# A change to a kernel

A Trainium2 kernel in Tile for eight cores. Each change is traced through the code before it is run; then its result is given, and at the end why.

## The inputs

From the reference program:

~~~python
kernel_name = 'mk_prb_d1_jaxref_r4_55c6e7'
~~~

The reference program's inputs, by name, type and shape, before any split over the cores:

~~~text
L0_attn_hidden_states: bfloat16 [4, 2048, 256]
L0_attn_Wq: bfloat16 [256, 256]
L0_attn_Wk: bfloat16 [256, 256]
L0_attn_Wv: bfloat16 [256, 256]
L0_attn_conv_q: bfloat16 [256, 4]
L0_attn_conv_k: bfloat16 [256, 4]
L0_attn_conv_v: bfloat16 [256, 4]
L0_attn_W_init: bfloat16 [1, 16, 16, 16]
L0_attn_ln_gamma: bfloat16 [16]
L0_attn_ln_beta: bfloat16 [16]
L0_attn_Wg: bfloat16 [256, 256]
L0_attn_Wo: bfloat16 [256, 256]
L0_ffn_Wr: bfloat16 [256, 16]
L0_ffn_br: bfloat16 [16]
L0_ffn_W1: bfloat16 [16, 256, 256]
L0_ffn_b1: bfloat16 [16, 256]
L0_ffn_g1: bfloat16 [16, 256]
L0_ffn_be1: bfloat16 [16, 256]
L0_ffn_W2: bfloat16 [16, 256, 256]
L0_ffn_b2: bfloat16 [16, 256]
~~~

## The kernel

This version passes the check below. Parts that the changes do not touch are left out, as marked.

~~~python
import numpy as np
import ml_dtypes
import concourse.bass as bass
import concourse.tile as tile
from concourse import mybir
BF = mybir.dt.bfloat16
F = mybir.dt.float32
F16 = mybir.dt.float16
U16 = mybir.dt.uint16
U32 = mybir.dt.uint32
I32 = mybir.dt.int32
ACT = mybir.ActivationFunctionType
ALU = mybir.AluOpType
AX = mybir.AxisListType
NT = 8
NTOK = 1024
E = 16
CAP = 192
HI = CAP // 16
NS = E * CAP
HS = CAP // 2
def input_shard_spec():
    return {}
def _consts():
    p = np.arange(128)
    ident = np.eye(128)
# ... lines 27 to 32 left out
    iota = np.tile(np.arange(16)[None, :], (128, 1))
    iotah = np.tile(np.arange(E * HI)[None, :], (128, 1))
# ... lines 35 to 43 left out
def kernel(tc, ins, outs):
    nc = tc.nc
    V, S, G, T, SY = nc.vector, nc.scalar, nc.gpsimd, nc.tensor, nc.sync
    g = lambda n: ins["L0_" + n]
    x_all = g("attn_hidden_states").rearrange("b l d -> (b l) d")
    pid = nc.partition_id()
# ... lines 50 to 61 left out
    ):
        def ps(name, tag, dt=F):
            n = 512 if dt == F else 1024
            return PS.tile([128, n], dt, name=name, tag=tag, bufs={"x": 4, "f": 3, "st": 1}[tag])
        xt = P.tile([128, NT, 256], BF, name="xt")
        xr = x_all.rearrange("(r t p) d -> p r t d", r=8, p=128)
        for i in range(4):
            SY.dma_start(out=xt[:, 2 * i:2 * i + 2], in_=xr[:, bass.ds(pid, 1), 2 * i:2 * i + 2, :].rearrange("p r t d -> p (r t) d"))
        xh = P.tile([3, 256], BF, name="xh")
        xr2 = x_all.rearrange("(r l) d -> r l d", r=8)
        SY.dma_start(out=xh[:], in_=xr2[bass.ds((pid + 7) % 8, 1), 1021:1024, :].rearrange("r l d -> (r l) d"))
        flag = P.tile([128, 1], F, name="flag")
        SY.dma_start(out=flag[:], in_=fl_d[bass.ds(pid, 1)].rearrange("r p o -> (r p) o"))
        w1m = P.tile([128, 4, 256], BF, name="w1m")
        SY.dma_start(out=w1m[:], in_=g("ffn_W1")[bass.ds(pid * 2, 2)].rearrange("e (k p) h -> p (e k) h", p=128))
        cbt = P.tile([128, cb.shape[1]], BF, name="cbt")
        S.dma_start(out=cbt[:], in_=cb_d[:])
        C = {}
# ... lines 80 to 83 left out
        cft = P.tile([128, cf.shape[1]], F, name="cft")
# ... lines 85 to 88 left out
        ident = C["ident"]
# ... lines 90 to 92 left out
        for n in "kvq":
            cvw[n] = P.tile([128, 2, 4], BF, name="cvw" + n)
        for n in ("k", "v", "q", "g", "o"):
            wnat[n] = P.tile([128, 2, 256], BF, name="wn_" + n)
        wr = P.tile([128, 2, 16], BF, name="wr")
        brb = P.tile([128, 16], BF, name="brb")
        S.dma_start(out=cvw["k"][:], in_=g("attn_conv_k").rearrange("(c p) j -> p c j", p=128))
        S.dma_start(out=wnat["k"][:], in_=g("attn_Wk").rearrange("(c p) i -> p c i", p=128))
        S.dma_start(out=wr[:], in_=g("ffn_Wr").rearrange("(c p) e -> p c e", p=128))
        S.dma_start(out=cft[:], in_=cf_d[:])
        SY.dma_start(out=brb[:], in_=g("ffn_br")[:].partition_broadcast(128))
        for n in ("v", "q"):
            SY.dma_start(out=wnat[n][:], in_=g("attn_W" + n).rearrange("(c p) i -> p c i", p=128))
            SY.dma_start(out=cvw[n][:], in_=g("attn_conv_" + n).rearrange("(c p) j -> p c j", p=128))
        b1r = P.tile([16, 256], BF, name="b1r")
        SY.dma_start(out=b1r[:], in_=g("ffn_b1")[:, :])
        gbr = P.tile([32, 256], BF, name="gbr")
        SY.dma_start(out=gbr[0:16, :], in_=g("ffn_g1")[:, :])
        SY.dma_start(out=gbr[16:32, :], in_=g("ffn_be1")[:, :])
        for n in ("g", "o"):
            SY.dma_start(out=wnat[n][:], in_=g("attn_W" + n).rearrange("(c p) i -> p c i", p=128))
        w0c = P.tile([128, 2, 16], BF, name="w0c")
        SY.dma_start(out=w0c[:], in_=g("attn_W_init").rearrange("o (c h) d v -> (o h d) c v", c=2))
        gb16 = P.tile([16, 2], BF, name="gb16")
        SY.dma_start(out=gb16[:, 0:1], in_=g("attn_ln_gamma").rearrange("(d o) -> d o", o=1))
        SY.dma_start(out=gb16[:, 1:2], in_=g("attn_ln_beta").rearrange("(d o) -> d o", o=1))
        b2r = P.tile([128, 256], BF, name="b2r")
        b1c = P.tile([128, 256], BF, name="b1c")
        id32 = P.tile([128, E * HI], F16, name="id32")
        G.memset(b2r[:], 0.0)
        G.memset(b1c[:], 0.0)
        G.memset(id32[:], 0.0)
        SY.dma_start(out=b2r[0:16, :], in_=g("ffn_b2")[:, :])
        w2 = P.tile([128, E, 2, 256], BF, name="w2")
        for e in range(0, E, 4):
            SY.dma_start(out=w2[:, e:e + 4], in_=g("ffn_W2")[e:e + 4].rearrange("e (k p) h -> p e k h", p=128))
        diag = {}
        for n in "kvq":
            cvf[n] = P.tile([128, 2, 4], F, name="cvf" + n)
            G.tensor_copy(cvf[n][:], cvw[n][:])
            G.tensor_scalar(cvf[n][:, :, 3], cvf[n][:, :, 3], 1.0, None, op0=ALU.add)
            diag[n] = P.tile([128, 2, 4, 128], BF, name="diag" + n)
            for c in range(2):
                for j in range(4):
                    G.tensor_scalar(diag[n][:, c, j], ident, cvf[n][:, c, j:j + 1], None, op0=ALU.mult)
        def rsqrt_ops(out, v, iters=2, tag="rs"):
            shp = list(v.shape)
            ti = W.tile(shp, I32, name="rs_i", tag=tag + "i", bufs=2)
            y = W.tile(shp, F, name="rs_y", tag=tag + "y", bufs=2)
            a = W.tile(shp, F, name="rs_a", tag=tag + "a", bufs=2)
# ... lines 143 to 150 left out
        def braid(*lists):
            n = max(len(l) for l in lists)
            for i in range(n):
                for l in lists:
                    if i < len(l):
                        l[i]()
        out_r = outs[0].rearrange("b l d -> (b l) d").rearrange("(r t p) d -> p r t d", r=8, p=128)
        ET = mybir.EngineType
        with tc.manual_schedule(engines={ET.PE, ET.Activation, ET.DVE}):
            st = P.tile([128, NT, 6], F, name="st")
            mv = P.tile([128, NT, 2], F, name="mv")
            ve = P.tile([128, NT], F, name="ve")
            rs = P.tile([128, NT], F, name="rs")
            xn = P.tile([128, NT, 256], BF, name="xn", tag="sq")
            xrT = P.tile([128, NT, 2, 128], BF, name="xrT", tag="xo")
            xnT = P.tile([128, 1032, 2], BF, name="xnT")
# ... lines 167 to 170 left out
            sth = P.tile([3, 6], F, name="sth")
            mvh = P.tile([3, 2], F, name="mvh")
            veh = P.tile([3, 1], F, name="veh")
            rsh = P.tile([3, 1], F, name="rsh")
            xnh = P.tile([3, 256], BF, name="xnh")
# ... lines 176 to 190 left out
            def wtrans(n):
                pt = ps("ptw", "x", BF)
                for a in range(2):
                    for b in range(2):
                        T.transpose(pt[:, a * 256 + b * 128:a * 256 + (b + 1) * 128], wnat[n][:, b, a * 128:(a + 1) * 128], ident)
                wT[n] = P.tile([128, 2, 256], BF, name="wT_" + n)
                S.activation(wT[n][:].rearrange("p a o -> p (a o)"), pt[:, 0:512], ACT.Copy)
# ... lines 198 to 224 left out
            for n in "kvq":
                act[n] = P.tile([128, 2, NTOK], BF, name=n + "T")
                pre[n] = P.tile([128, 2, 1028], BF, name="pre" + n, tag="pre", bufs=2)
            def proj_halo(n):
                ph = ps("ph", "x")
                for oc in range(2):
                    for ic in range(2):
                        T.matmul(ph[:, oc * 4:oc * 4 + 3], lhsT=wT[n][:, ic, oc * 128:(oc + 1) * 128], rhs=xnT[:, 0:3, ic], start=(ic == 0), stop=(ic == 1))
                S.activation(pre[n][:, :, 0:3], ph[:, 0:8].rearrange("p (c q) -> p c q", c=2)[:, :, 0:3], ACT.Copy)
            def proj(n, oc, hf):
                pp = ps("pp", "x")
                for ic in range(2):
                    T.matmul(pp[:], lhsT=wT[n][:, ic, oc * 128:(oc + 1) * 128], rhs=xnT[:, 3 + hf * 512:3 + (hf + 1) * 512, ic], start=(ic == 0), stop=(ic == 1))
                S.activation(pre[n][:, oc, 3 + hf * 512:3 + (hf + 1) * 512], pp[:], ACT.Copy)
            def conv(n, oc, hf):
                pc = ps("pc", "x")
                for j in range(4):
                    T.matmul(pc[:], lhsT=diag[n][:, oc, j], rhs=pre[n][:, oc, hf * 512 + j:hf * 512 + j + 512], start=(j == 0), stop=(j == 3))
                S.activation(act[n][:, oc, hf * 512:(hf + 1) * 512], pc[:], ACT.Silu)
# ... lines 244 to 247 left out
            wsum = P.tile([128, 16], F, name="wsum")
            V.tensor_copy(wsum[:], pl[:, 128:144])
            L = P.tile([128, NT, 16], F, name="L")
# ... lines 251 to 255 left out
            mx = P.tile([128, NT, 8], F, name="mx")
            mi = P.tile([128, NT, 8], U32, name="mi")
# ... lines 258 to 261 left out
            idxf = P.tile([128, 2, NT], F, name="idxf")
            V.tensor_copy(idxf[:].rearrange("p k t -> p t k"), mi[:, :, 0:2])
            ex = P.tile([128, NT, 16], F, name="ex")
            e2 = P.tile([128, NT], F, name="e2")
            V.tensor_tensor(ex[:], L[:], mx[:, :, 0:1].to_broadcast(b3), op=ALU.subtract)
            V.tensor_tensor(e2[:], mx[:, :, 1], mx[:, :, 0], op=ALU.subtract)
            oh = P.tile([128, 2 * NT, 16], BF, name="oh")
# ... lines 269 to 271 left out
            M = P.tile([128, NT, 16], BF, name="M")
            V.tensor_tensor(M[:], oh[:, 0:NT], oh[:, NT:2 * NT], op=ALU.add)
            S.activation(ex[:], ex[:], ACT.Exp)
            S.activation(e2[:], e2[:], ACT.Exp)
            pr = ps("pr", "f")
            T.matmul(pr[:, 0:128], lhsT=C["tri"], rhs=M[:].rearrange("p t e -> p (t e)"), start=True, stop=True)
            for i in range(NT - 1):
                T.matmul(pr[:, (i + 1) * 16:128].rearrange("p (t e) -> p t e", e=16), lhsT=C["ones"], rhs=M[:, i:i + 1, :].to_broadcast([128, NT - 1 - i, 16]), start=False, stop=True, skip_group_check=True)
            w1c = P.tile([128, 8, 4, 256], BF, name="w1c", tag="w1c")
            w1s = P.tile([128, 4], F, name="w1s")
            w1x = P.tile([128, 4, 256], BF, name="w1x")
            V.tensor_reduce(out=w1s[:], in_=w1m[:], op=ALU.add, axis=AX.X)
            b1s = P.tile([16, 1], F, name="b1s")
            V.tensor_reduce(out=b1s[:], in_=b1r[:], op=ALU.add, axis=AX.X)
            V.tensor_scalar(w1s[:], w1s[:], 1.0 / 256, None, op0=ALU.mult)
            rk4 = P.tile([128, 2, 128], F, name="rk4")
            V.tensor_tensor(rk4[:], oh[:].rearrange("p (k t) e -> p k (t e)", k=2), pr[:, 0:128].unsqueeze(1).to_broadcast([128, 2, 128]), op=ALU.mult)
            V.tensor_scalar(w1x[:, 0], w1m[:, 0], w1s[:, 0:1], None, op0=ALU.subtract)
            rank = P.tile([128, 16], F, name="rank")
            V.tensor_reduce(out=rank[:], in_=rk4[:].rearrange("p k (t e) -> p (k t) e", e=16), op=ALU.add, axis=AX.X)
            V.tensor_scalar(w1x[:, 1], w1m[:, 1], w1s[:, 1:2], None, op0=ALU.subtract)
            valid = P.tile([128, 16], F, name="valid")
            slot = P.tile([128, 16], F, name="slot")
            si = P.tile([128, 3, 16], I32, name="si")
# ... lines 296 to 301 left out
            sume = P.tile([128, NT], F, name="sume")
# ... lines 303 to 305 left out
            den = P.tile([128, NT], F, name="den")
            V.tensor_scalar(den[:], e2[:], 1.0, None, op0=ALU.add)
            V.tensor_scalar(sume[:], sume[:], 1e-9, None, op0=ALU.mult)
            lhf = P.tile([128, 2, 16], F, name="lhf")
            V.tensor_copy(lhf[:], si[:, 1:3])
            V.tensor_tensor(den[:], den[:], sume[:], op=ALU.max)
            wk = P.tile([128, 2, NT], F, name="wk")
            ohl = P.tile([128, 16, 16], BF, name="ohl")
            V.tensor_tensor(ohl[:], C["iota"].unsqueeze(1).to_broadcast(b4), lhf[:, 0].unsqueeze(2).to_broadcast(b4), op=ALU.is_equal)
            V.reciprocal(wk[:, 0], den[:])
            X = P.tile([128, 16, E * HI], BF, name="X", tag="xu")
            for kt in range(16):
                (G if kt % 4 == 3 else V).tensor_scalar(X[:, kt], C["iotah"], lhf[:, 1, kt:kt + 1], None, op0=ALU.is_equal)
                if kt == 1:
                    V.tensor_tensor(wk[:, 1], wk[:, 0], e2[:], op=ALU.mult)
            ohlt = P.tile([128, 16, 32], F16, name="ohlt")
            V.tensor_tensor(ohlt[:, :, 0:16].rearrange("p (k t) l -> p k t l", k=2), ohl[:].rearrange("p (k t) l -> p k t l", k=2), C["tokid"].unsqueeze(1).unsqueeze(3).to_broadcast([128, 2, NT, 16]), op=ALU.mult)
            V.tensor_tensor(ohlt[:, :, 16:32], ohl[:], wk[:].rearrange("p k t -> p (k t)").unsqueeze(2).to_broadcast(b4), op=ALU.mult)
            Y = P.tile([128, 16, 8], F, name="Y")
            V.tensor_tensor(Y[:], C["bm"].unsqueeze(1).to_broadcast([128, 16, 8]), slot[:].unsqueeze(2).to_broadcast([128, 16, 8]), op=ALU.mult)
            V.tensor_scalar(b1s[:], b1s[:], 1.0 / 256, None, op0=ALU.mult)
            V.tensor_scalar(b1c[0:16, :], b1r[:], b1s[:, 0:1], None, op0=ALU.subtract)
            with tc.collective(replica_groups=[list(range(8))], shared_outs=[w1c[:]], sems=1) as cc:
                cc.remote_dma_broadcast_einops(w1c[:].rearrange("p r a h -> p r (a h)"), w1x[:].rearrange("p a h -> p (a h)"), remote_sem=cc.sems[0], repeat="R p f -> S p R f")
                cc.wait_inc(cc.sems[0], 16, acquire=[w1c[:]])
            w1v = w1c[:].rearrange("p r (e k) h -> p (r e) k h", e=2)
            proj_halo("v")
            for q in quads:
# ... lines 334 to 336 left out
            sq["k"] = P.tile([128, 2, NTOK], BF, name="sqk", tag="sq", bufs=1)
# ... lines 338 to 345 left out
            sidx = P.tile([128, 130], U16, name="sidx")
# ... lines 347 to 353 left out
            idx = P.tile([128, E * HI], U16, name="idx")
# ... lines 355 to 358 left out
            xg = P.tile([128, NS, 2], BF, name="xg", tag="xy")
            xn32 = xnT[:].rearrange("p q c -> p (q c)").bitcast(U32)
            xg32 = xg[:].rearrange("p q c -> p (q c)").bitcast(U32)
            for gi in range(4):
                G.indirect_copy(xg32[:, gi * 768:(gi + 1) * 768], xn32[:, 3:3 + NTOK], idx[:, gi * 48:(gi + 1) * 48], True)
            pgt = ps("pgt", "f", BF)
            for c in range(2):
                T.transpose(pgt[:, c * 32:(c + 1) * 32], gbr[:, c * 128:(c + 1) * 128], ident[0:32, 0:32])
            gbt = P.tile([128, 2, 32], F, name="gbt")
            V.tensor_copy(gbt[:].rearrange("p c e -> p (c e)"), pgt[:, 0:64])
            ssq = {}
            def ssq_sum(n):
                psq = ps("psq", "f")
                for t in range(NT):
                    for c in range(2):
                        T.matmul(psq[:, t * 16 + c * 8:t * 16 + c * 8 + 8], lhsT=sq[n][:, c, t * 128:(t + 1) * 128], rhs=C["headsel"], start=True, stop=True)
                ssq[n] = P.tile([128, 128], F, name="ssq" + n)
                V.tensor_scalar(ssq[n][:], psq[:, 0:128], 1e-12, None, op0=ALU.add)
            ssq_sum("k")
            rk = P.tile([128, 128], F, name="rk")
# ... lines 379 to 381 left out
            w0s = P.tile([128, 2], F, name="w0s")
            w0f = P.tile([128, 2, 16], F, name="w0f")
            w0b = P.tile([128, 2, 128], BF, name="w0b")
# ... lines 385 to 389 left out
            wb = P.tile([128, E * HI, 16], BF, name="wb")
            def wbcast(lo):
                pw = ps("pw", "f")
                for j in range(2):
                    T.matmul(pw[:, j * 192:(j + 1) * 192], lhsT=ident[:, 16 + lo + j:17 + lo + j].to_broadcast([128, 128]), rhs=id32[:], start=True, stop=True)
                S.activation(wb[:, :, lo:lo + 2].rearrange("p h l -> p l h"), pw[:, 0:384].rearrange("p (l h) -> p l h", l=2), ACT.Copy)
            ktok = P.tile([128, NT, 256], BF, name="ktok")
            vtok = P.tile([128, NT, 256], BF, name="vtok")
# ... lines 398 to 413 left out
            um = P.tile([128, 256], BF, name="um")
            V.tensor_copy(um[:], pu[:, 0:256])
            uall = P.tile([128, 8, 256], BF, name="uall", tag="xu")
            with tc.collective(replica_groups=[list(range(8))], shared_outs=[uall[:]], sems=1) as cc:
                cc.remote_dma_broadcast_einops(uall[:], um[:], remote_sem=cc.sems[0], repeat="R p f -> S p R f")
                cc.wait_inc(cc.sems[0], 16, acquire=[uall[:]])
            sq["q"] = P.tile([128, 2, NTOK], BF, name="sqq", tag="sq", bufs=1)
            for c in range(2):
                G.tensor_tensor(sq["q"][:, c], act["q"][:, c], act["q"][:, c], op=ALU.mult)
            kT, qT = act["k"], act["q"]
            qp = P.tile([128, 2, 2, NTOK], BF, name="qp")
# ... lines 425 to 427 left out
            upar = P.tile([128, 256], BF, name="upar")
            sb0 = P.tile([128, 2, 128], BF, name="sb0")
            def get_sb0():
                V.tensor_scalar(upar[:], uall[:, bass.ds((pid // 2) * 2, 1), :].rearrange("p r f -> p (r f)"), flag[:, 0:1], None, op0=ALU.mult)
                V.tensor_tensor(sb0[:], upar[:].rearrange("p (c f) -> p c f", c=2), C["blk"].unsqueeze(1).to_broadcast([128, 2, 128]), op=ALU.mult)
                V.tensor_tensor(sb0[:], sb0[:], w0b[:], op=ALU.add)
            gbc = P.tile([128, 2], F, name="gbc")
            wog = P.tile([128, 2, 256], BF, name="wog")
            wob = P.tile([128, 2, 256], BF, name="wob")
            Mb = P.tile([128, 2, 256], BF, name="Mb")
            def late_weights():
                wtrans("g")
                wtrans("o")
                pgb = ps("pgb", "x")
                T.matmul(pgb[:, 0:2], lhsT=C["rep16"][0:16, :], rhs=gb16[:], start=True, stop=True)
                V.tensor_copy(gbc[:], pgb[:, 0:2])
                V.tensor_scalar(wog[:], wT["o"][:], gbc[:, 0:1], None, op0=ALU.mult)
                V.tensor_scalar(wob[:], wT["o"][:], gbc[:, 1:2], None, op0=ALU.mult)
            def late_m():
                pM = ps("pM", "x")
                for a in range(2):
                    for c in range(2):
                        T.matmul(pM[:, a * 256:(a + 1) * 256], lhsT=wnat["g"][:, c, a * 128:(a + 1) * 128], rhs=wob[:, c, :], start=(c == 0), stop=(c == 1))
                S.activation(Mb[:].rearrange("p a o -> p (a o)"), pM[:], ACT.Copy)
            yT = P.tile([128, NS + 8, 2], BF, name="yT")
            G.memset(yT[:, NS:NS + 8, :], 0.0)
            NP = E // 2
            hb, hsq, rr, rb, hn, gt, psv = {}, {}, {}, {}, {}, {}, {}
            def f_h(p):
                hb[p] = W.tile([128, 2, 2, CAP], BF, name="hb", bufs=4)
                hsq[p] = W.tile([128, 2, 2, CAP], BF, name="hsq", bufs=2)
                for j in range(2):
                    e = 2 * p + j
                    ph_ = ps("psh", "f")
                    for co in range(2):
                        dst = ph_[:, co * CAP:(co + 1) * CAP]
                        for k in range(2):
                            T.matmul(dst, lhsT=w1v[:, e, k, co * 128:(co + 1) * 128], rhs=xg[:, e * CAP:(e + 1) * CAP, k], start=(k == 0), stop=False)
                        T.matmul(dst, lhsT=b1c[:, co * 128:(co + 1) * 128], rhs=ident[:, e:e + 1].to_broadcast([128, CAP]), start=False, stop=True)
                    S.activation(hb[p][:, j].rearrange("p c s -> p (c s)"), ph_[:, 0:2 * CAP], ACT.Copy)
                    G.tensor_tensor(hsq[p][:, j], hb[p][:, j], hb[p][:, j], op=ALU.mult)
            def f_var(p):
                psv = ps("psv", "f")
                for j in range(2):
                    for s in range(2):
                        for co in range(2):
                            T.matmul(psv[0:HS, j * 2 + s:j * 2 + s + 1], lhsT=hsq[p][:, j, co, s * HS:(s + 1) * HS], rhs=C["inv"], start=(co == 0), stop=(co == 1))
                var = W.tile([HS, 4], F, name="var", bufs=2)
                rr[p] = W.tile([HS, 4], BF, name="rr", bufs=2)
                return [lambda: V.tensor_scalar(var[:], psv[0:HS, 0:4], 1e-5, None, op0=ALU.add)] + rsqrt_ops(rr[p][:], var[:], 2, tag="rsf")
            def f_rb(p):
                prr = ps("prr", "f")
                for j in range(4):
                    T.matmul(prr[:, j * HS:(j + 1) * HS], lhsT=rr[p][:, j:j + 1].to_broadcast([HS, 128]), rhs=ident[0:HS, 0:HS], start=True, stop=True)
                rb[p] = W.tile([128, 2, CAP], BF, name="rb", bufs=2)
                S.activation(rb[p][:].rearrange("p e s -> p (e s)"), prr[:, 0:2 * CAP], ACT.Copy)
            def f_hn(p):
                hn[p] = W.tile([128, 2, 2, CAP], BF, name="hn", bufs=3)
                V.tensor_tensor(hn[p][:], hb[p][:], rb[p][:].unsqueeze(2).to_broadcast([128, 2, 2, CAP]), op=ALU.mult)
                for j in range(2):
                    e = 2 * p + j
                    for co in range(2):
                        G.tensor_scalar(hn[p][:, j, co], hn[p][:, j, co], gbt[:, co, e:e + 1], gbt[:, co, 16 + e:17 + e], op0=ALU.mult, op1=ALU.add)
            def f_gelu(p):
                gt[p] = W.tile([128, 2, 2, CAP], BF, name="gt", bufs=2)
                S.activation(gt[p][:].rearrange("p e c s -> p (e c s)"), hn[p][:].rearrange("p e c s -> p (e c s)"), ACT.Gelu)
            def f_y(p, j):
                e = 2 * p + j
                py = ps("py", "f")
                for oc in range(2):
                    dst = py[:, oc * CAP:(oc + 1) * CAP]
                    for k in range(2):
                        T.matmul(dst, lhsT=w2[:, e, k, oc * 128:(oc + 1) * 128], rhs=gt[p][:, j, k, :], start=(k == 0), stop=False)
                    T.matmul(dst, lhsT=b2r[:, oc * 128:(oc + 1) * 128], rhs=ident[:, e:e + 1].to_broadcast([128, CAP]), start=False, stop=True)
                return lambda: V.tensor_tensor(yT[:, e * CAP:(e + 1) * CAP, :].rearrange("p s c -> p c s"), py[:, 0:2 * CAP].rearrange("p (c s) -> p c s", c=2), wb[:, e * HI:(e + 1) * HI, :].rearrange("p h l -> p (h l)").unsqueeze(1).to_broadcast([128, 2, CAP]), op=ALU.mult)
            pst = None
            osb = P.tile([128, NT, 256], BF, name="osb", tag="xo")
            osum = P.tile([128, NT, 16], F, name="osum")
            ro = P.tile([128, NT, 16], F, name="ro")
            zT = P.tile([128, NT, 2, 128], BF, name="zT")
            smk, snap, osq, z1 = {}, {}, {}, {}
            def a_s(u, half):
                if half == 0:
                    smk[u] = W.tile([128, 4, 2, 4, 64], BF, name="smk", bufs=2)
                pS = [ps("pS", "x") for _ in range(2)]
                for t2 in range(2):
                    for c in range(2):
                        for ab in range(2):
                            for i in range(2):
                                r = half * 2 + i
                                tok = (2 * u + t2) * 128 + ab * 64
                                col = t2 * 256 + c * 128
                                T.matmul(pS[i][ab * 64:(ab + 1) * 64, col:col + 128].rearrange("p (a q) -> p a q", a=2), lhsT=kT[32 * r:32 * r + 32, c, tok:tok + 64], rhs=qp[32 * r:32 * r + 32, c, :, tok:tok + 64], start=True, stop=True)
                return [lambda i=i: V.tensor_tensor(smk[u][:, half * 2 + i].rearrange("p t a q -> p (t a) q"), pS[i][:].rearrange("p (a q) -> p a q", a=8), C["cmask"].unsqueeze(1).to_broadcast([128, 8, 64]), op=ALU.mult) for i in range(2)]
            def a_snap(t, ab):
                def f():
                    snap[t, ab] = W.tile([128, 2, 128], BF, name="stb", bufs=5)
                    if not (t == 0 and ab == 0):
                        V.tensor_tensor(snap[t, ab][:], pst[:, 0:256].rearrange("p (c f) -> p c f", c=2), C["blk"].unsqueeze(1).to_broadcast([128, 2, 128]), op=ALU.mult)
                return f
            def a_state(t, ab):
                psl = slice(ab * 64, (ab + 1) * 64)
                for c in range(2):
                    T.matmul(pst[:, c * 128:(c + 1) * 128], lhsT=ktok[psl, t, c * 128:(c + 1) * 128], rhs=vtok[psl, t, c * 128:(c + 1) * 128], start=(t == 0 and ab == 0 and c == 0), stop=True, skip_group_check=True)
            def a_av(t):
                po = ps("po", "x")
                for c in range(2):
                    T.matmul(po[:, c * 128:(c + 1) * 128], lhsT=qT[:, c, t * 128:(t + 1) * 128], rhs=sb0[:, c], start=(c == 0), stop=True, skip_group_check=True)
                for ab in range(2):
                    if t == 0 and ab == 0:
                        continue
                    for c in range(2):
                        T.matmul(po[ab * 64:(ab + 1) * 64, c * 128:(c + 1) * 128], lhsT=qT[:, c, t * 128 + ab * 64:t * 128 + (ab + 1) * 64], rhs=snap[t, ab][:, c], start=False, stop=True, skip_group_check=True)
                for h in range(16):
                    c, r, par = h // 8, (h % 8) // 2, h % 2
                    for ab in range(2):
                        psl = slice(ab * 64, (ab + 1) * 64)
                        T.matmul(po[psl, h * 16:(h + 1) * 16], lhsT=smk[t // 2][psl, r, t % 2, c * 2 + par], rhs=vtok[psl, t, h * 16:(h + 1) * 16], start=False, stop=True, skip_group_check=True)
                S.activation(osb[:, t], po[:, 0:256], ACT.Copy)
                osq[t] = W.tile([128, 256], BF, name="osq", bufs=2)
                S.activation(osq[t][:], po[:, 0:256], ACT.Square, scale=0.25)
            def a_osum(t):
                return lambda: V.tensor_reduce(out=osum[:, t], in_=osq[t][:].rearrange("p (h d) -> p h d", h=16), op=ALU.add, axis=AX.X)
            def a_ro(u):
                sl = slice(2 * u, 2 * u + 2)
                return [lambda: V.tensor_tensor(osum[:, sl], osum[:, sl], ssq["q"][:, 2 * u * 16:(2 * u + 2) * 16].rearrange("p (t h) -> p t h", h=16), op=ALU.add)] + rsqrt_ops(ro[:, sl], osum[:, sl], 2, tag="rso")
            def a_z1(t):
                z1[t] = W.tile([128, 256], BF, name="z1", bufs=3)
                G.tensor_tensor(z1[t][:].rearrange("p (h d) -> p h d", h=16), osb[:, t].rearrange("p (h d) -> p h d", h=16), ro[:, t].unsqueeze(2).to_broadcast([128, 16, 16]), op=ALU.mult)
            def a_z(t):
                pg = ps("pg", "x")
                for c in range(2):
                    T.matmul(pg[:, 0:256], lhsT=xnT[:, 3 + t * 128:3 + (t + 1) * 128, c], rhs=wT["g"][:, c, :], start=(c == 0), stop=(c == 1))
                return lambda: V.tensor_tensor(z1[t][:], pg[:, 0:256], z1[t][:], op=ALU.mult)
            def a_zt(t):
                pz = ps("pz", "x", BF)
                for c in range(2):
                    T.transpose(pz[:, c * 128:(c + 1) * 128], z1[t][:, c * 128:(c + 1) * 128], ident)
                S.activation(zT[:, t].rearrange("p c q -> p (c q)"), pz[:, 0:256], ACT.Copy)
            chain = []
            chain2 = []
            for s in range(14):
                todo = []
                if 0 <= s - 8 < NT:
                    a_zt(s - 8)
                if 0 <= s - 3 < NT:
                    a_av(s - 3)
                p = s - 3
                if 0 <= p < NP:
                    f_gelu(p)
                p = s - 2
                if 0 <= p < NP:
                    f_rb(p)
                    todo.append(lambda p=p: f_hn(p))
                if s < NP:
                    f_h(s)
                u, half = divmod(s, 2)
                if u < 4:
                    todo += a_s(u, half)
                if s == 0:
                    pst = ps("pst", "st")
                if 0 <= s - 1 < NP:
                    chain += f_var(s - 1)
                if s == 1:
                    ssq_sum("q")
                    todo.append(lambda: V.tensor_scalar(ssq["q"][:], ssq["q"][:], 1e-5, None, op0=ALU.mult))
                    late_weights()
                if s == 2:
                    late_m()
                    todo.append(get_sb0)
                p = s - 3
                ys = []
                if 0 <= p < NP:
                    todo.append(f_y(p, 0))
                    todo.append(f_y(p, 1))
                t = s - 2
                if 0 <= t < NT:
                    todo.insert(1, a_snap(t, 0))
                    todo.insert(2, lambda t=t: a_state(t, 0))
                    todo.insert(4, a_snap(t, 1))
                    if t < NT - 1:
                        todo.insert(5, lambda t=t: a_state(t, 1))
                if 0 <= s - 4 < NT:
                    todo.append(a_osum(s - 4))
                if 0 <= s - 7 < NT:
                    a_z1(s - 7)
                    todo.append(a_z(s - 7))
                for f in todo:
                    f()
                    if chain:
                        chain.pop(0)()
                while chain:
                    chain.pop(0)()
                if s - 4 >= 0 and (s - 4) % 2 == 1 and (s - 4) // 2 < 4:
                    chain += a_ro((s - 4) // 2)
                    while chain:
                        chain.pop(0)()
            yg = P.tile([128, 2064, 2], BF, name="yg", tag="xy")
            y32 = yT[:].rearrange("p q c -> p (q c)").bitcast(U32)
            yg32 = yg[:].rearrange("p q c -> p (q c)").bitcast(U32)
            for a, n in ((0, 768), (768, 768), (1536, 528)):
                G.indirect_copy(yg32[:, a:a + n], y32, sidx[:, a // 16:(a + n) // 16], True)
            for s in range(14, 16):
                if s - 8 < NT:
                    a_zt(s - 8)
                if s - 7 < NT:
                    a_z1(s - 7)
                    a_z(s - 7)()
            oall4 = P.tile([128, 4, 8, 256], BF, name="oall4", tag="w1c")
            mine = [P.tile([128, 256], BF, name=f"mine{i}") for i in range(NT)]
            for t in range(NT):
                pf = ps("pf", "f")
                T.matmul(pf[:, 0:256], lhsT=ident, rhs=xt[:, t], start=True, stop=True, skip_group_check=True)
                for c in range(2):
                    T.matmul(pf[:, 0:256], lhsT=xnT[:, 3 + t * 128:3 + (t + 1) * 128, c], rhs=Mb[:, c], start=False, stop=True, skip_group_check=True)
# ... lines 643 to 649 left out
                with tc.collective(replica_groups=[list(range(8))], shared_outs=[dst], sems=1) as cc:
                    cc.remote_dma_broadcast_einops(dst, mine[t][:], remote_sem=cc.sems[0], repeat="R p f -> S p R f")
                    cc.wait_inc(cc.sems[0], 16, acquire=[dst])
                SY.dma_start(out=out_r[:, :, t, :], in_=dst)
~~~

## The check

Each version is built for the chip and then run in the instruction-level simulator with its race detector on. The run must end, and the outputs must be finite and agree with the reference within bounds. A version can fail by a data race, a semaphore race, a deadlock, NaN or inf, wrong values, a read of memory that it has not written, or a refusal by the build. The simulator fills memory that was never written with NaN and refuses most reads of bytes that still belong to an earlier tile. Tile gives a tile its slot at its first write; tiles of one tag take their slots in the order in which the code first writes them, while other ready work may be reordered; a deadlock over slots is found when the kernel is built. The race detector takes semaphore waits and drains, with what follows from them, as order. Queue order serves between TensorE's matmuls and transposes, except in the row-tile case below; on another engine it does not order a compute instruction's write after an earlier compute instruction's read, whatever the distance. It also counts as data races, when nothing orders them, two engines on one PSUM bank and 32-partition quadrant, reads included; two matmuls from different row tiles of one tiling mode into one bank and quadrant; and two Pool instructions in which different Q7 cores both read or both write the same 16 partitions, the cores being counted from each operand's start partition. A wait on an engine's compute instruction covers its earlier compute instructions. Most reads of SBUF or PSUM bytes last written under another tensor's name are refused, padding included.

## Change 1, to the kernel above

~~~diff
--- before.py
+++ after.py
@@ -106,9 +106,10 @@
             SY.dma_start(out=cvw[n][:], in_=g("attn_conv_" + n).rearrange("(c p) j -> p c j", p=128))
         b1r = P.tile([16, 256], BF, name="b1r")
         SY.dma_start(out=b1r[:], in_=g("ffn_b1")[:, :])
-        gbr = P.tile([32, 256], BF, name="gbr")
+        gbr = P.tile([48, 256], BF, name="gbr")
         SY.dma_start(out=gbr[0:16, :], in_=g("ffn_g1")[:, :])
         SY.dma_start(out=gbr[16:32, :], in_=g("ffn_be1")[:, :])
+        SY.dma_start(out=gbr[32:48, :], in_=g("ffn_b2")[:, :])
         for n in ("g", "o"):
             SY.dma_start(out=wnat[n][:], in_=g("attn_W" + n).rearrange("(c p) i -> p c i", p=128))
         w0c = P.tile([128, 2, 16], BF, name="w0c")
@@ -116,13 +117,10 @@
         gb16 = P.tile([16, 2], BF, name="gb16")
         SY.dma_start(out=gb16[:, 0:1], in_=g("attn_ln_gamma").rearrange("(d o) -> d o", o=1))
         SY.dma_start(out=gb16[:, 1:2], in_=g("attn_ln_beta").rearrange("(d o) -> d o", o=1))
-        b2r = P.tile([128, 256], BF, name="b2r")
         b1c = P.tile([128, 256], BF, name="b1c")
         id32 = P.tile([128, E * HI], F16, name="id32")
-        G.memset(b2r[:], 0.0)
         G.memset(b1c[:], 0.0)
         G.memset(id32[:], 0.0)
-        SY.dma_start(out=b2r[0:16, :], in_=g("ffn_b2")[:, :])
         w2 = P.tile([128, E, 2, 256], BF, name="w2")
         for e in range(0, E, 4):
             SY.dma_start(out=w2[:, e:e + 4], in_=g("ffn_W2")[e:e + 4].rearrange("e (k p) h -> p e k h", p=128))
@@ -313,14 +311,13 @@
             ohl = P.tile([128, 16, 16], BF, name="ohl")
             V.tensor_tensor(ohl[:], C["iota"].unsqueeze(1).to_broadcast(b4), lhf[:, 0].unsqueeze(2).to_broadcast(b4), op=ALU.is_equal)
             V.reciprocal(wk[:, 0], den[:])
+            ohlt = P.tile([128, 16, 32], F16, name="ohlt")
+            V.tensor_tensor(ohlt[:, :, 0:16].rearrange("p (k t) l -> p k t l", k=2), ohl[:].rearrange("p (k t) l -> p k t l", k=2), C["tokid"].unsqueeze(1).unsqueeze(3).to_broadcast([128, 2, NT, 16]), op=ALU.mult)
+            V.tensor_tensor(wk[:, 1], wk[:, 0], e2[:], op=ALU.mult)
+            V.tensor_tensor(ohlt[:, :, 16:32], ohl[:], wk[:].rearrange("p k t -> p (k t)").unsqueeze(2).to_broadcast(b4), op=ALU.mult)
             X = P.tile([128, 16, E * HI], BF, name="X", tag="xu")
             for kt in range(16):
-                (G if kt % 4 == 3 else V).tensor_scalar(X[:, kt], C["iotah"], lhf[:, 1, kt:kt + 1], None, op0=ALU.is_equal)
-                if kt == 1:
-                    V.tensor_tensor(wk[:, 1], wk[:, 0], e2[:], op=ALU.mult)
-            ohlt = P.tile([128, 16, 32], F16, name="ohlt")
-            V.tensor_tensor(ohlt[:, :, 0:16].rearrange("p (k t) l -> p k t l", k=2), ohl[:].rearrange("p (k t) l -> p k t l", k=2), C["tokid"].unsqueeze(1).unsqueeze(3).to_broadcast([128, 2, NT, 16]), op=ALU.mult)
-            V.tensor_tensor(ohlt[:, :, 16:32], ohl[:], wk[:].rearrange("p k t -> p (k t)").unsqueeze(2).to_broadcast(b4), op=ALU.mult)
+                V.tensor_scalar(X[:, kt], C["iotah"], lhf[:, 1, kt:kt + 1], None, op0=ALU.is_equal)
             Y = P.tile([128, 16, 8], F, name="Y")
             V.tensor_tensor(Y[:], C["bm"].unsqueeze(1).to_broadcast([128, 16, 8]), slot[:].unsqueeze(2).to_broadcast([128, 16, 8]), op=ALU.mult)
             V.tensor_scalar(b1s[:], b1s[:], 1.0 / 256, None, op0=ALU.mult)
@@ -363,9 +360,10 @@
                 G.indirect_copy(xg32[:, gi * 768:(gi + 1) * 768], xn32[:, 3:3 + NTOK], idx[:, gi * 48:(gi + 1) * 48], True)
             pgt = ps("pgt", "f", BF)
             for c in range(2):
-                T.transpose(pgt[:, c * 32:(c + 1) * 32], gbr[:, c * 128:(c + 1) * 128], ident[0:32, 0:32])
-            gbt = P.tile([128, 2, 32], F, name="gbt")
-            V.tensor_copy(gbt[:].rearrange("p c e -> p (c e)"), pgt[:, 0:64])
+                T.transpose(pgt[:, c * 48:(c + 1) * 48], gbr[:, c * 128:(c + 1) * 128], ident[0:48, 0:48])
+            gbt = P.tile([128, 2, 48], F, name="gbt")
+            V.tensor_copy(gbt[:].rearrange("p c e -> p (c e)"), pgt[:, 0:96])
+            b2t = gbt[:, :, 32:48]
             ssq = {}
             def ssq_sum(n):
                 psq = ps("psq", "f")
@@ -453,19 +451,19 @@
             G.memset(yT[:, NS:NS + 8, :], 0.0)
             NP = E // 2
             hb, hsq, rr, rb, hn, gt, psv = {}, {}, {}, {}, {}, {}, {}
-            def f_h(p):
-                hb[p] = W.tile([128, 2, 2, CAP], BF, name="hb", bufs=4)
-                hsq[p] = W.tile([128, 2, 2, CAP], BF, name="hsq", bufs=2)
-                for j in range(2):
-                    e = 2 * p + j
-                    ph_ = ps("psh", "f")
-                    for co in range(2):
-                        dst = ph_[:, co * CAP:(co + 1) * CAP]
-                        for k in range(2):
-                            T.matmul(dst, lhsT=w1v[:, e, k, co * 128:(co + 1) * 128], rhs=xg[:, e * CAP:(e + 1) * CAP, k], start=(k == 0), stop=False)
-                        T.matmul(dst, lhsT=b1c[:, co * 128:(co + 1) * 128], rhs=ident[:, e:e + 1].to_broadcast([128, CAP]), start=False, stop=True)
-                    S.activation(hb[p][:, j].rearrange("p c s -> p (c s)"), ph_[:, 0:2 * CAP], ACT.Copy)
-                    G.tensor_tensor(hsq[p][:, j], hb[p][:, j], hb[p][:, j], op=ALU.mult)
+            def f_h(p, j):
+                if j == 0:
+                    hb[p] = W.tile([128, 2, 2, CAP], BF, name="hb", bufs=4)
+                    hsq[p] = W.tile([128, 2, 2, CAP], BF, name="hsq", bufs=2)
+                e = 2 * p + j
+                ph_ = ps("psh", "f")
+                for co in range(2):
+                    dst = ph_[:, co * CAP:(co + 1) * CAP]
+                    for k in range(2):
+                        T.matmul(dst, lhsT=w1v[:, e, k, co * 128:(co + 1) * 128], rhs=xg[:, e * CAP:(e + 1) * CAP, k], start=(k == 0), stop=False)
+                    T.matmul(dst, lhsT=b1c[:, co * 128:(co + 1) * 128], rhs=ident[:, e:e + 1].to_broadcast([128, CAP]), start=False, stop=True)
+                S.activation(hb[p][:, j].rearrange("p c s -> p (c s)"), ph_[:, 0:2 * CAP], ACT.Copy)
+                G.tensor_tensor(hsq[p][:, j], hb[p][:, j], hb[p][:, j], op=ALU.mult)
             def f_var(p):
                 psv = ps("psv", "f")
                 for j in range(2):
@@ -495,11 +493,9 @@
                 e = 2 * p + j
                 py = ps("py", "f")
                 for oc in range(2):
-                    dst = py[:, oc * CAP:(oc + 1) * CAP]
                     for k in range(2):
-                        T.matmul(dst, lhsT=w2[:, e, k, oc * 128:(oc + 1) * 128], rhs=gt[p][:, j, k, :], start=(k == 0), stop=False)
-                    T.matmul(dst, lhsT=b2r[:, oc * 128:(oc + 1) * 128], rhs=ident[:, e:e + 1].to_broadcast([128, CAP]), start=False, stop=True)
-                return lambda: V.tensor_tensor(yT[:, e * CAP:(e + 1) * CAP, :].rearrange("p s c -> p c s"), py[:, 0:2 * CAP].rearrange("p (c s) -> p c s", c=2), wb[:, e * HI:(e + 1) * HI, :].rearrange("p h l -> p (h l)").unsqueeze(1).to_broadcast([128, 2, CAP]), op=ALU.mult)
+                        T.matmul(py[:, oc * CAP:(oc + 1) * CAP], lhsT=w2[:, e, k, oc * 128:(oc + 1) * 128], rhs=gt[p][:, j, k, :], start=(k == 0), stop=(k == 1))
+                return [lambda oc=oc: V.scalar_tensor_tensor(yT[:, e * CAP:(e + 1) * CAP, oc], in0=py[:, oc * CAP:(oc + 1) * CAP], scalar=b2t[:, oc, e:e + 1], in1=wb[:, e * HI:(e + 1) * HI, :].rearrange("p h l -> p (h l)"), op0=ALU.add, op1=ALU.mult) for oc in range(2)]
             pst = None
             osb = P.tile([128, NT, 256], BF, name="osb", tag="xo")
             osum = P.tile([128, NT, 16], F, name="osum")
@@ -529,15 +525,20 @@
                 psl = slice(ab * 64, (ab + 1) * 64)
                 for c in range(2):
                     T.matmul(pst[:, c * 128:(c + 1) * 128], lhsT=ktok[psl, t, c * 128:(c + 1) * 128], rhs=vtok[psl, t, c * 128:(c + 1) * 128], start=(t == 0 and ab == 0 and c == 0), stop=True, skip_group_check=True)
-            def a_av(t):
-                po = ps("po", "x")
-                for c in range(2):
-                    T.matmul(po[:, c * 128:(c + 1) * 128], lhsT=qT[:, c, t * 128:(t + 1) * 128], rhs=sb0[:, c], start=(c == 0), stop=True, skip_group_check=True)
-                for ab in range(2):
-                    if t == 0 and ab == 0:
-                        continue
-                    for c in range(2):
-                        T.matmul(po[ab * 64:(ab + 1) * 64, c * 128:(c + 1) * 128], lhsT=qT[:, c, t * 128 + ab * 64:t * 128 + (ab + 1) * 64], rhs=snap[t, ab][:, c], start=False, stop=True, skip_group_check=True)
+            po_ = {}
+            def a_av(t, part):
+                if part == 0:
+                    po_[t] = ps("po", "x")
+                    po = po_[t]
+                    for c in range(2):
+                        T.matmul(po[:, c * 128:(c + 1) * 128], lhsT=qT[:, c, t * 128:(t + 1) * 128], rhs=sb0[:, c], start=(c == 0), stop=True, skip_group_check=True)
+                    for ab in range(2):
+                        if t == 0 and ab == 0:
+                            continue
+                        for c in range(2):
+                            T.matmul(po[ab * 64:(ab + 1) * 64, c * 128:(c + 1) * 128], lhsT=qT[:, c, t * 128 + ab * 64:t * 128 + (ab + 1) * 64], rhs=snap[t, ab][:, c], start=False, stop=True, skip_group_check=True)
+                    return
+                po = po_[t]
                 for h in range(16):
                     c, r, par = h // 8, (h % 8) // 2, h % 2
                     for ab in range(2):
@@ -565,69 +566,77 @@
                     T.transpose(pz[:, c * 128:(c + 1) * 128], z1[t][:, c * 128:(c + 1) * 128], ident)
                 S.activation(zT[:, t].rearrange("p c q -> p (c q)"), pz[:, 0:256], ACT.Copy)
             chain = []
-            chain2 = []
-            for s in range(14):
-                todo = []
-                if 0 <= s - 8 < NT:
-                    a_zt(s - 8)
-                if 0 <= s - 3 < NT:
-                    a_av(s - 3)
-                p = s - 3
-                if 0 <= p < NP:
-                    f_gelu(p)
-                p = s - 2
-                if 0 <= p < NP:
-                    f_rb(p)
-                    todo.append(lambda p=p: f_hn(p))
-                if s < NP:
-                    f_h(s)
+            def pop(n=1):
+                for _ in range(n):
+                    if chain:
+                        chain.pop(0)()
+            def run(fs):
+                for f in fs:
+                    f()
+                    pop()
+            NSLOT = 14
+            for s in range(NSLOT):
+                ok = lambda i, n=NT: 0 <= i < n
+                if ok(s - 3):
+                    f_gelu(s - 3)
+                if ok(s - 2):
+                    f_rb(s - 2)
+                if ok(s):
+                    f_h(s, 0)
                 u, half = divmod(s, 2)
-                if u < 4:
-                    todo += a_s(u, half)
+                sm_ = a_s(u, half) if u < 4 else []
                 if s == 0:
                     pst = ps("pst", "st")
-                if 0 <= s - 1 < NP:
+                if ok(s - 2):
+                    f_hn(s - 2)
+                if ok(s - 2):
+                    a_snap(s - 2, 0)()
+                y0 = f_y(s - 3, 0) if ok(s - 3) else []
+                if ok(s - 2):
+                    a_state(s - 2, 0)
+                run(sm_[0:1])
+                if ok(s - 1):
                     chain += f_var(s - 1)
+                run(y0)
+                if ok(s):
+                    f_h(s, 1)
+                if ok(s - 2):
+                    a_snap(s - 2, 1)()
+                    pop()
+                if ok(s - 3):
+                    a_av(s - 3, 0)
+                run(sm_[1:2])
+                if ok(s - 2) and s - 2 < NT - 1:
+                    a_state(s - 2, 1)
+                y1 = f_y(s - 3, 1) if ok(s - 3) else []
                 if s == 1:
                     ssq_sum("q")
-                    todo.append(lambda: V.tensor_scalar(ssq["q"][:], ssq["q"][:], 1e-5, None, op0=ALU.mult))
+                    V.tensor_scalar(ssq["q"][:], ssq["q"][:], 1e-5, None, op0=ALU.mult)
                     late_weights()
                 if s == 2:
                     late_m()
-                    todo.append(get_sb0)
-                p = s - 3
-                ys = []
-                if 0 <= p < NP:
-                    todo.append(f_y(p, 0))
-                    todo.append(f_y(p, 1))
-                t = s - 2
-                if 0 <= t < NT:
-                    todo.insert(1, a_snap(t, 0))
-                    todo.insert(2, lambda t=t: a_state(t, 0))
-                    todo.insert(4, a_snap(t, 1))
-                    if t < NT - 1:
-                        todo.insert(5, lambda t=t: a_state(t, 1))
-                if 0 <= s - 4 < NT:
-                    todo.append(a_osum(s - 4))
-                if 0 <= s - 7 < NT:
+                    get_sb0()
+                run(y1)
+                if ok(s - 8):
+                    a_zt(s - 8)
+                if ok(s - 7):
                     a_z1(s - 7)
-                    todo.append(a_z(s - 7))
-                for f in todo:
-                    f()
-                    if chain:
-                        chain.pop(0)()
-                while chain:
-                    chain.pop(0)()
-                if s - 4 >= 0 and (s - 4) % 2 == 1 and (s - 4) // 2 < 4:
+                    a_z(s - 7)()
+                    pop()
+                if ok(s - 3):
+                    a_av(s - 3, 1)
+                pop(20)
+                if ok(s - 4):
+                    a_osum(s - 4)()
+                if ok(s - 4) and (s - 4) % 2 == 1:
                     chain += a_ro((s - 4) // 2)
-                    while chain:
-                        chain.pop(0)()
+            pop(20)
             yg = P.tile([128, 2064, 2], BF, name="yg", tag="xy")
             y32 = yT[:].rearrange("p q c -> p (q c)").bitcast(U32)
             yg32 = yg[:].rearrange("p q c -> p (q c)").bitcast(U32)
             for a, n in ((0, 768), (768, 768), (1536, 528)):
                 G.indirect_copy(yg32[:, a:a + n], y32, sidx[:, a // 16:(a + n) // 16], True)
-            for s in range(14, 16):
+            for s in range(NSLOT, 16):
                 if s - 8 < NT:
                     a_zt(s - 8)
                 if s - 7 < NT:
~~~

### Trace

1. Hunks in the diff's order.
- `gbr` grows from 32 to 48 partitions, with a third DMA of `ffn_b2` into rows 32:48.
- `b2r`, its memset and its DMA go.
- `ohlt` and `wk[:, 1]` move ahead of the `X` loop, and all 16 `X` writes go to VectorE.
- `pgt` transposes become 48 wide, `gbt` becomes `[128, 2, 48]`, and `b2t` is a view of it.
- `f_h` is split by `j` (tiles `hb`, `hsq`, `psh`).
- `f_y` drops its bias matmul and returns two `scalar_tensor_tensor` closures.
- `a_av` is split into part 0 and part 1, with `po` (tag "x", 4 slots) held between them.
- The slot loop is rewritten: the order on PE, ACT and DVE changes, and `chain` may carry over from one slot to the next.

2. Are the bias bytes written before they are read? Three DMAs fill `gbr` rows 0:16, 16:32 and 32:48, so all 48 rows are written. The transposes use `ident[0:48, 0:48]` and give `pgt[:, 0:48]` and `[48:96]`. The copy reads `pgt[:, 0:96]`, exactly what was written. The bf16 output runs have even length 48 and start at bytes 0 and 96, both multiples of 4, as the Trainium skill's PSUM page asks of 2-byte transposes. In `gbt`, columns 0:16 are g1, 16:32 are be1 and 32:48 are b2. `f_hn` still indexes `e` and `16 + e`, which stay right.

3. Is the new `f_y` arithmetic legal and equal? PSUM result plus `b2t[:, oc, e:e + 1]`, times `wb`, is the old (matmul + bias) * wb. The scalar is `[128, 1]` fp32. `in0` is the only PSUM tensor input and `in1` is in SBUF, so the limit of one PSUM tensor input holds. All start at partition 0. The output `yT[:, e*CAP:(e+1)*CAP, oc]` is 192 elements, as are both inputs. With `stop=(k == 1)` the group ends correctly. Each `oc` group's first matmul clears the bank's bits only after the previous group has finished, so no partial sum is lost.

4. `wk` and `ohlt`: `wk[:, 0]` comes from `V.reciprocal`, then `wk[:, 1]` is written, then the `ohlt` upper half reads both. The producer precedes the reader, and Tile inserts the waits. Closed. Moving `X` from G to V changes only the engine.

5. PSUM tag "x" (4 slots) with `po` held: is it exhausted? In slot 4 the order is pS0, pS1, po. pS0 is freed by `run(sm_[0:1])` and pS1 by `run(sm_[1:2])`. In slot 8 it is po, pz, pg, three live at most. Slot 1 has ptw, ptw and pgb after pS0 and pS1 have their readers. The tag by itself suffices.

6. Tag "f" (3 slots): prr is freed by ACT, psh by ACT, py by `run(y0)`, and psv by the first closure of `f_var`. In order, prr and psh are released before py and psv are consumed. At most py, psv and psh overlap, and py and psv need DVE to move. Enough as long as DVE advances.

7. `chain` carried over: `a_ro(0)` is appended at the end of s=5 and drained in s=6. The body of `rsqrt_ops` is partly left out, so its length is not known here. `a_z1(0)` comes at s=7, after the `pop(20)` of s=6. With a list of around ten this drains; the exact count rests on omitted lines.

8. The W tiles with few slots come next. `snap` has 5: at s, `(s-3,0)`, `(s-3,1)`, `(s-2,0)` and `(s-2,1)` are live before `a_av(s - 3, 0)` reads the first two, so 4 fit. `gt` has 2: `f_gelu(s-3)` and both `f_y` calls fall in the same slot. `hsq` has 2: `hsq[s]` replaces `hsq[s-2]`, last read by `f_var(s-2)` in slot s-1. `z1` has 3 and lives for two slots. `osq` has 2: written in slot t+3, read in t+4. These close.

9. `smk` has `bufs=2`. It is created in `a_s` with `half == 0`, at s=2u, and written by the closures that `run(sm_[0:1])` and `run(sm_[1:2])` issue on DVE. Its readers are the matmuls of `a_av(t, 1)`: `lhsT=smk[t // 2][psl, r, t % 2, c * 2 + par]`.
- s=0 and 1: `smk[0]` is written (slot A).
- s=2 and 3: `smk[1]` is written (slot B). At the end of s=3, `a_av(0, 1)` reads `smk[0]`.
- s=4: u=2, half=0, so `run(sm_[0:1])` makes the first write of `smk[2]`. Both slots are taken. A frees only after the last reader of `smk[0]`, which is `a_av(1, 1)`, since 1 // 2 = 0. That call is `a_av(s - 3, 1)` at s=4, near the end of the same slot.
Before the change `a_av(s - 3)` stood at the top of the slot, ahead of this write, and so freed A first.

10. Could PE reach `a_av(1, 1)` while DVE waits on `smk[2]`? The engines PE, Activation and DVE are under `tc.manual_schedule`, so their written order stands. DVE is stopped at the first closure of `sm_`. Behind it in DVE order come `run(y0)`, then `a_snap(2, 1)`. On PE, ahead of `a_av(1, 1)`, stands `a_state(2, 1)`, which writes `pst[:, c * 128:(c + 1) * 128]`. `a_snap(2, 1)` reads `pst[:, 0:256]` and is traced before that write, so the matmul must wait for it. `a_snap(2, 1)` cannot issue until DVE gets past the write of `smk[2]`.

11. The cycle closes: DVE write of `smk[2]` → release of `smk[0]` → PE `a_av(1, 1)` → PE `a_state(2, 1)` → DVE `a_snap(2, 1)` → DVE write of `smk[2]`. Could a different slot be free? `smk[1]` in B is read by `a_av(2, 1)` and `a_av(3, 1)`, at s=5 and s=6, later still. Could the PE part be hoisted? The manual order forbids it. The second `py`, from `f_y(1, 1)`, likewise precedes `a_av(1, 1)`, while the first py and psv still await DVE. The same conflict would return at s=6 with `smk[3]` and `a_av(3, 1)`.

12. Does anything fail earlier? Slots 0 to 3 find `smk` slots free, `sb0` is written by `get_sb0` at s=2 before `a_av(0, 0)` at s=3, and `snap[0, 0]` is never read. The new operands raised no refusal in steps 2 and 3.

13. Ranking: the wait on the `smk` slot is certain on every schedule that keeps the manual order, and is met when slots are allocated at build. The carried `chain` is only a weak doubt. The forecast is a deadlock over the two `smk` slots at s=4, because the last reader moved behind the next tile's first write.

Verdict before the run: it deadlocks (chance of passing: 4 in 100).

### Result

The version deadlocked.

~~~text
concourse.bass_interp.DeadlockException: Deadlock detected!
Tile oall4_2159 (needed by I-2179, InstRemoteDMABroadcastHostgenTriggerAnt from kernel.py::659) is waiting for a slot of tag 'w1c' of pool 'sb' (bufs=1); all of that tag's slots are held by w1c_431.
Tile smk_1232 (needed by I-1266, InstTensorTensor from kernel.py::517) is waiting for a slot of tag 'smk' (without tag= or offset=, a tile's tag is its name) of pool 'wk' (bufs=2); all of that tag's slots are held by smk_846, smk_997.
If the tiles on a line above must be live at the same time, raise bufs= for their tag or give some of them another tag.
Core 0, ins I-1281, InstTensorScalarPtr from kernel.py::498 deadlocked waiting for instruction I-1266, InstTensorTensor from kernel.py::517 to start in instruction I-1281
Core 0, ins I-1282, InstTensorScalarPtr from kernel.py::475 deadlocked waiting for instruction I-1281, InstTensorScalarPtr from kernel.py::498 to start in instruction I-1282
Core 0, ins I-1283, InstTensorScalarPtr from kernel.py::498 deadlocked waiting for instruction I-1282, InstTensorScalarPtr from kernel.py::475 to start in instruction I-1283
Core 0, ins I-1283, InstTensorScalarPtr from kernel.py::498 deadlocked waiting for instruction I-1281, InstTensorScalarPtr from kernel.py::498 to start in instruction I-1283
Core 0, ins I-1284, InstTensorScalarPtr from kernel.py::141 deadlocked waiting for instruction I-1282, InstTensorScalarPtr from kernel.py::475 to complete in instruction I-1284
Core 0, ins I-1284, InstTensorScalarPtr from kernel.py::141 deadlocked waiting for instruction I-1283, InstTensorScalarPtr from kernel.py::498 to start in instruction I-1284
Core 0, ins I-1295, InstTensorTensor from kernel.py::522 deadlocked waiting for instruction I-1284, InstTensorScalarPtr from kernel.py::141 to start in instruction I-1295
[cut]
~~~

## Trying a fix

Steps 9 to 11 found it: smk_1232 is `smk[2]`, smk_846 and smk_997 are `smk[0]` and `smk[1]`; I-1266 is the mask multiply, line 517, and I-1295 the queued `a_snap`, line 522. The `w1c` wait only follows. Half-size tiles in five slots keep the split `a_av`.

~~~diff
--- before.py
+++ after.py
@@ -481,5 +481,5 @@
                 S.activation(rb[p][:].rearrange("p e s -> p (e s)"), prr[:, 0:2 * CAP], ACT.Copy)
             def f_hn(p):
-                hn[p] = W.tile([128, 2, 2, CAP], BF, name="hn", bufs=3)
+                hn[p] = W.tile([128, 2, 2, CAP], BF, name="hn", bufs=2)
                 V.tensor_tensor(hn[p][:], hb[p][:], rb[p][:].unsqueeze(2).to_broadcast([128, 2, 2, CAP]), op=ALU.mult)
                 for j in range(2):
@@ -504,6 +504,5 @@
             smk, snap, osq, z1 = {}, {}, {}, {}
             def a_s(u, half):
-                if half == 0:
-                    smk[u] = W.tile([128, 4, 2, 4, 64], BF, name="smk", bufs=2)
+                smk[u, half] = W.tile([128, 2, 2, 4, 64], BF, name="smk", bufs=5)
                 pS = [ps("pS", "x") for _ in range(2)]
                 for t2 in range(2):
@@ -515,8 +514,8 @@
                                 col = t2 * 256 + c * 128
                                 T.matmul(pS[i][ab * 64:(ab + 1) * 64, col:col + 128].rearrange("p (a q) -> p a q", a=2), lhsT=kT[32 * r:32 * r + 32, c, tok:tok + 64], rhs=qp[32 * r:32 * r + 32, c, :, tok:tok + 64], start=True, stop=True)
-                return [lambda i=i: V.tensor_tensor(smk[u][:, half * 2 + i].rearrange("p t a q -> p (t a) q"), pS[i][:].rearrange("p (a q) -> p a q", a=8), C["cmask"].unsqueeze(1).to_broadcast([128, 8, 64]), op=ALU.mult) for i in range(2)]
+                return [lambda i=i: V.tensor_tensor(smk[u, half][:, i].rearrange("p t a q -> p (t a) q"), pS[i][:].rearrange("p (a q) -> p a q", a=8), C["cmask"].unsqueeze(1).to_broadcast([128, 8, 64]), op=ALU.mult) for i in range(2)]
             def a_snap(t, ab):
                 def f():
-                    snap[t, ab] = W.tile([128, 2, 128], BF, name="stb", bufs=5)
+                    snap[t, ab] = W.tile([128, 2, 128], BF, name="stb", bufs=4)
                     if not (t == 0 and ab == 0):
                         V.tensor_tensor(snap[t, ab][:], pst[:, 0:256].rearrange("p (c f) -> p c f", c=2), C["blk"].unsqueeze(1).to_broadcast([128, 2, 128]), op=ALU.mult)
@@ -544,5 +543,5 @@
                     for ab in range(2):
                         psl = slice(ab * 64, (ab + 1) * 64)
-                        T.matmul(po[psl, h * 16:(h + 1) * 16], lhsT=smk[t // 2][psl, r, t % 2, c * 2 + par], rhs=vtok[psl, t, h * 16:(h + 1) * 16], start=False, stop=True, skip_group_check=True)
+                        T.matmul(po[psl, h * 16:(h + 1) * 16], lhsT=smk[t // 2, r // 2][psl, r % 2, t % 2, c * 2 + par], rhs=vtok[psl, t, h * 16:(h + 1) * 16], start=False, stop=True, skip_group_check=True)
                 S.activation(osb[:, t], po[:, 0:256], ACT.Copy)
                 osq[t] = W.tile([128, 256], BF, name="osq", bufs=2)
~~~

At s=4 the fifth half tile finds a free slot; at s=5, 6 and 7 the half needed back was last read at s=4, 4 and 6. The extra 2048 bytes per partition are paid by `hn` (1536) and `stb` (512), whose live tiles number one and four. The PSUM tags close by count. What remains is the left-out length of `rsqrt_ops`, on which the drained `chain` rests, and a fault that the deadlock hid. Chance of passing: 83 in 100.

The patched version passed the check.

The run confirms that a fifth half-size `smk` slot removes the cycle, and that two `hn` and four `stb` slots suffice for the check; it does not show whether those two cuts were needed for space. The patched version was not run on a chip. The patch cures the fault for the check and keeps the split `a_av` and the new slot order. It gives up one spare slot each of `hn` and `stb`, so less may overlap there.

## Why change 1 failed

The deciding rule is Tile's: a tag's slot frees only after the last access of its tile, here a read, and the next tile takes a free slot at its first write. `tc.manual_schedule` keeps the written order on TensorE and VectorE, so neither engine can step past the wait.

Before the change, `a_av(s - 3)` stood at the top of the slot. It freed `smk[0]` ahead of the first write of `smk[2]`, and two slots were enough.

On a chip. The build stops while the instructions are being ordered, so no program exists and nothing reaches a chip.

The trace in hindsight. Step 9 decided the result, and steps 10 and 11 closed the cycle; the printed part of the message does not show the TensorE half, which rests on the code. Step 7 rests on left-out `rsqrt_ops` lines, and its "around ten" is a guess. The pass of the patched version settles the doubts of steps 5 to 8 for the checker, and shows that the four live tiles counted in step 8 fit four `stb` slots. It also settles the new operands of steps 2 and 3, whose lines the patch leaves as the change wrote them. The later stall predicted for s=6 under two slots was not run.

To carry over. When a hand-ordered loop moves a tile's last read later, or moves earlier the first write of the tile that takes over its slot, compare the two places, and follow the engine orders for a cycle before trusting the old `bufs`.
